# A change to a kernel

A Trainium2 kernel in raw Bass. Each change is traced through the code before it is run; then its result is given, and at the end why.

## The inputs

From the reference program:

~~~python
kernel_name = 'mk_seq_postln_d1_jaxref_r4_3dbb13'
~~~

The reference program's inputs, by name, type and shape:

~~~text
L0_attn_u: float32 [2, 2048, 256]
L0_attn_in_proj_w: float32 [256, 1288]
L0_attn_conv_weight: float32 [768, 1, 4]
L0_attn_conv_bias: float32 [768]
L0_attn_dt_bias: float32 [8]
L0_attn_A_log: float32 [8]
L0_attn_D_param: float32 [8]
L0_attn_norm_weight: float32 [512]
L0_attn_out_proj_w: float32 [512, 256]
L0_ffn_Wr: float32 [256, 8]
L0_ffn_W1: float32 [8, 256, 1024]
L0_ffn_b1: float32 [8, 1024]
L0_ffn_W2: float32 [8, 1024, 256]
L0_ffn_b2: float32 [8, 256]
~~~

## The kernel

This version passes the check below. Parts that the changes do not touch are left out, as marked.

~~~python
from contextlib import ExitStack
import numpy as np
import concourse.bass as bass
from concourse import mybir
ALU = mybir.AluOpType
ACT = mybir.ActivationFunctionType
AX = mybir.AxisListType.X
F32 = mybir.dt.float32
I32 = mybir.dt.int32
P = 128
NB, L, D = 2, 2048, 256
DI, NS, NH, HD = 512, 128, 8, 64
TAPS = 4
NPROJ = 2 * DI + 2 * NS + NH
XT_TILES = (DI + 2 * NS) // P
XD_TILES = DI // P
NE, FF = 8, 1024
EPS = 1e-5
T = NB * L
NC = T // P
BLOCKS = T // P + NE
LATE = 3
KD, KF, KI = D // P, FF // P, DI // P
M_ID, M_LE, M_GT, M_LT = range(4)
N_MASKS = 4
CW = N_MASKS * P + BLOCKS + NE + NC + P
FILLS = 7
CONV = (TAPS - 1) * XT_TILES
SP_STEPS = 20
TABLES = 2
ROUTE_ONEHOT = 8
def constants():
    k, m = np.arange(P)[:, None], np.arange(P)[None, :]
    masks = [k == m, k <= m, k > m, k < m]
    c, rest = np.zeros((P, CW), np.float32), N_MASKS * P
    for n, mask in enumerate(masks):
        c[:, n * P:(n + 1) * P] = mask
    c[:, rest:rest + BLOCKS] = np.arange(BLOCKS)
    c[:, rest + BLOCKS:rest + BLOCKS + NE] = NE - np.arange(NE)
    chunk = np.arange(NC)
    c[:, rest + BLOCKS + NE:CW - P] = (chunk % NB) * L + (chunk // NB) * P + k + 1
    c[:, CW - P:] = np.arange(P)
    return c
def wait(eng, sem, n):
    if not isinstance(n, int) or n > 0:
        eng.wait_ge(sem, n)
def settled(eng, turns):
    eng.sem_inc(turns, 1)
def edge(eng, sem, c, n):
    if isinstance(c, int):
        wait(eng, sem, n)
def on(c):
    return not isinstance(c, int) or 0 <= c < NC
def mamba_steps(eng, step, first):
    peeled, lag = 8, 6
    for t in range(first, peeled):
        step(t, t % 2)
    with eng.Fori(peeled // 2, NC // 2 - 1) as j:
        for par in range(2):
            step(2 * j + par, par)
    for t in range(NC - 2, NC + lag):
        step(t, t % 2)
def pre_steps(eng, pair_step):
    for pair in range(4):
        pair_step(pair, pair)
    with eng.Fori(1, NC // 8) as q:
        for r in range(4):
            pair_step(4 * q + r, r)
def block_steps(eng, step, first, last, before=None):
    for i in range(first, 8):
        step(i, i % 4, None)
    with eng.Fori(2, BLOCKS // 4 - 1) as j:
        held = before(j) if before else None
        for r in range(4):
            step(4 * j + r, r, held)
    for i in range(BLOCKS - 4, last):
        step(i, i % 4, None)
def build(nc, u, in_proj_w, conv_w, conv_b, dt_bias, a_log, d_param, norm_w, out_proj_w,
          wr, w1, b1, w2, b2, consts, out):
    x1_rows = nc.dram_tensor("x1_rows", [T + 1, D], F32, kind="Internal").ap()
    ctx = ExitStack()
    with ctx:
        wsize = KD * FF + KF * D
        wtotal = NE * wsize
        arena = ctx.enter_context(nc.sbuf_tensor("arena", [P, 53100], F32))
        at = [0]
        def carve(*shape):
            n = int(np.prod(shape))
            v = arena[:, at[0]:at[0] + n]
            at[0] += n
            if len(shape) == 2:
                v = v.rearrange("p (a b) -> p a b", a=shape[0])
            elif len(shape) == 3:
                v = v.rearrange("p (a b c) -> p a b c", a=shape[0], b=shape[1])
            return v
# ... lines 96 to 100 left out
        ident = masks[:, M_ID, :]
# ... lines 102 to 106 left out
        half_neg = carve(2)
        logits = carve(NC, NE)
        wr_sb = carve(KD, NE)
# ... lines 110 to 138 left out
        GT = 4
# ... lines 140 to 145 left out
        w_in = carve(KD, NPROJ)
        w_out = carve(KI, D)
# ... lines 148 to 159 left out
        uT = [carve(KD, P) for _ in range(2)]
        u_res = [carve(D) for _ in range(2)]
        xs = [carve(XT_TILES, P) for _ in range(2)]
        zs = [carve(DI) for _ in range(2)]
        xdt = [carve(NH, HD) for _ in range(2)]
        state = [carve(NH, HD) for _ in range(2)]
        sdec = [carve(NH, HD) for _ in range(2)]
        y = [carve(NH, HD) for _ in range(2)]
        yT = carve(KI, P)
        x1T = carve(KD, P)
        cbm = [carve(P) for _ in range(2)]
        b_sb = [carve(P) for _ in range(2)]
        ssq = carve(2)
        rms = carve(2)
        bst = [carve(6) for _ in range(2)]
        mv = [carve(2) for _ in range(2)]
# ... lines 176 to 181 left out
        xdd = [carve(NH, HD) for _ in range(2)]
# ... lines 183 to 185 left out
        em = [carve(NH, P) for _ in range(2)]
        junk = carve(DI)
        touch = carve(1)
# ... lines 189 to 199 left out
        bank = [ctx.enter_context(nc.psum_tensor(f"bank{n}", [P, 512], F32)) for n in range(8)]
        def sem(name):
            return ctx.enter_context(nc.semaphore(name))
# ... lines 203 to 209 left out
        s_pool_turns, s_dve_turns, s_sp_turns = sem("pool_turns"), sem("dve_turns"), sem("sp_turns")
# ... lines 211 to 222 left out
        s_ures = [sem(f"u_res_loaded{n}") for n in range(2)]
        s_x1st = [sem(f"x1_stored{n}") for n in range(2)]
        q_table = sem("table_touched")
        q_ut, q_ute = sem("u_and_x1_transposed"), sem("uT_and_x1T_ready")
        q_inx, q_xbe, q_tap, q_halo = sem("xbc_product"), sem("xbc_ready"), sem("last_tap_ready"), sem("halo_copied")
        q_conv, q_silx = sem("conv_steps"), sem("xs_ready")
        q_inz, q_silz = sem("z_product"), sem("zs_ready")
        q_xt, q_xte = sem("x_transposed"), sem("x_ready")
        q_bc, q_be, q_cbm = sem("b_and_cb"), sem("b_ready"), sem("cb_masked")
        q_ub, q_seg, q_exp, q_m = sem("a_mask_ready"), sem("segment_sums"), sem("decay_ready"), sem("m_ready")
        q_xdt, q_xdd, q_xd = sem("xdt_ready"), sem("xdd_ready"), sem("xD_ready")
        q_y, q_yv, q_sq = sem("y_products"), sem("y_steps"), sem("y_squared")
        q_st, q_sd, q_s = sem("state_product"), sem("state_decayed"), sem("state_updated")
        q_rms, q_yt, q_yte = sem("rms_steps"), sem("y_transposed"), sem("yT_ready")
        q_op, q_r, q_rstd, q_x1 = sem("out_product"), sem("residual_steps"), sem("rstd_steps"), sem("x1_ready")
        q_lg, q_lge = sem("logit_product"), sem("logits_ready")
# ... lines 239 to 247 left out
        def chunk_rows(c, par):
            return (c - par) * (P // 2) + par * L
        def heads(all_chunks, c, n=HD):
            return (all_chunks[:, bass.ds(c, 1), :].rearrange("p o h -> p (o h)").unsqueeze(2)
                    .broadcast_to([P, NH, n]))
        block = ctx.enter_context(nc.Block())
        @block.sync
        def _(sp):
            sp.dma_start(w_in[:, :, :], in_proj_w.rearrange("(k p) n -> p k n", p=P)).then_inc(s_param, 16)
            sp.dma_start(cst, consts).then_inc(s_const, 16)
            sp.dma_start(dtb_row, dt_bias.partition_broadcast(P)).then_inc(s_param, 16)
            sp.dma_start(negA, a_log.partition_broadcast(P)).then_inc(s_param, 16)
            def load_pair(pair, r):
                wait(sp, s_pre_t, pair - 3)
                sp.dma_start(pre_u[r], u[:, bass.ds(pair * P, P), :].rearrange("b p d -> p b d")).then_inc(s_pre_u[r], 16)
            pre_steps(sp, load_pair)
            sp.dma_start(w_out[:, :, :], out_proj_w.rearrange("(k p) n -> p k n", p=P)).then_inc(s_param2, 16)
            sp.dma_start(nw_col, norm_w).then_inc(s_param2, 16)
            sp.dma_start(cw_sb[:, :, :], conv_w).then_inc(s_param2, 16)
            sp.dma_start(cb_sb, conv_b).then_inc(s_param2, 16)
            sp.dma_start(d_row, d_param.partition_broadcast(P)).then_inc(s_param2, 16)
            sp.dma_start(wr_sb[:, :, :], wr.rearrange("(k p) e -> p k e", p=P)).then_inc(s_param2, 16)
            sp.wait_ge(s_fill, 1)
            sp.dma_start(x1_rows[T:T + 1, :], zrow[0:1, :]).then_inc(s_zrow, 16)
            def step(t, par):
                if on(t - 5):
                    wait(sp, q_x1, t - 4)
                    settled(sp, s_sp_turns)
                    sp.dma_start(x1_rows[bass.ds(chunk_rows(t - 5, 1 - par), P), :], u_res[1 - par]
                                 ).then_inc(s_x1st[1 - par], 16)
                if on(t + 2):
                    wait(sp, q_ut, t + 1)
                    c = t + 2
                    sp.dma_start(u_in[par], u[par, bass.ds((c - par) * (P // 2), P), :]).then_inc(s_uin[par], 16)
                c, p = t - 3, 1 - par
                if on(c):
                    if not isinstance(t, int) or t >= 5:
                        wait(sp, q_ut, t + 2)
                    wait(sp, s_x1st[p], 8 * (c - 2 - p) + 16)
                    settled(sp, s_sp_turns)
                    sp.dma_start(u_res[p], u[p, bass.ds((c - p) * (P // 2), P), :]).then_inc(s_ures[p], 16)
            mamba_steps(sp, step, -2)
            sp.wait_ge(q_lge, NC)
            sp.wait_ge(q_s, NC)
            sp.wait_ge(q_x1, NC)
            sp.wait_ge(q_sq, NC)
# ... lines 294 to 301 left out
        def _(pool):
            pool.memset(zrow, 0.0).then_inc(s_fill, 1)
            pool.memset(ones, 1.0).then_inc(s_fill, 1)
            pool.memset(half_neg, -0.5).then_inc(s_fill, 1)
            pool.memset(state[0][:, :, :], 0.0).then_inc(s_fill, 1)
            pool.memset(state[1][:, :, :], 0.0).then_inc(s_fill, 1)
            for par in range(2):
                pool.memset(xbc[par][:, :, 0:TAPS - 1], 0.0).then_inc(s_fill, 1)
# ... lines 310 to 314 left out
            def step(t, par):
                c, p = t - 1, 1 - par
                if on(c):
                    wait(pool, q_xte, c + 1)
                    wait(pool, q_st, c - 1)
                    pool.tensor_tensor(xdd[p], x_sb[p], heads(dd_all, c), ALU.mult).then_inc(q_xdd, 1)
                    wait(pool, q_yv, 4 * (c - 1))
                    pool.tensor_tensor(xD[p], x_sb[p], d_row.unsqueeze(2).broadcast_to([P, NH, HD]),
                                       ALU.mult).then_inc(q_xd, 1)
                c, p = t, par
                if on(c):
                    wait(pool, q_seg, c - 1)
                    pool.tensor_tensor(ub[p], heads(a_all, c, P), masks[:, M_LE, :].unsqueeze(1)
                                       .broadcast_to([P, NH, P]), ALU.mult).then_inc(q_ub, 1)
                c, p = t - 2, par
                if on(c):
                    wait(pool, q_s, c - 1)
                    pool.tensor_tensor(sdec[p], state[p], heads(cd_all, c), ALU.mult).then_inc(q_sd, 1)
                c, p = t - 3, 1 - par
                if on(c):
                    wait(pool, q_sq, c + 1)
                    wait(pool, q_r, 3 * (c - 2) + 1)
                    settled(pool, s_pool_turns)
                    pool.tensor_scalar(rms[:, p:p + 1], ssq[:, p:p + 1], 1.0 / DI, EPS, ALU.mult, ALU.add
                                       ).then_inc(q_rms, 1)
                    wait(pool, q_rms, 2 * c + 1)
                    pool.tensor_tensor(rms[:, p:p + 1], rms[:, p:p + 1], half_neg[:, 0:1], ALU.pow).then_inc(q_rms, 1)
                c, p = t - 4, par
                if on(c):
                    wait(pool, q_r, 3 * c + 3)
                    wait(pool, q_x1, c - 1)
                    settled(pool, s_pool_turns)
                    pool.tensor_scalar(rstd[:, p:p + 1], mv[p][:, 1:2], EPS, None, ALU.add).then_inc(q_rstd, 1)
                    wait(pool, q_rstd, 2 * c + 1)
                    pool.tensor_tensor(rstd[:, p:p + 1], rstd[:, p:p + 1], half_neg[:, 0:1], ALU.pow
                                       ).then_inc(q_rstd, 1)
            mamba_steps(pool, step, 0)
            pool.wait_ge(s_route, 1)
# ... lines 353 to 356 left out
            def bstep(i, r, held):
                ok = lambda k: not isinstance(k, int) or 0 <= k < BLOCKS
                if ok(i + 2):
                    c, q = i + 2, (r + 2) % 4
                    wait(pool, g_y, c - 3)
                    pool.tensor_copy(idx_col[q], idx_i[:, bass.ds(c, 1)]).then_inc(g_idx, 1)
                    wait(pool, g_idx, c + 1)
                    settled(pool, s_pool_turns)
# ... lines 365 to 367 left out
                if ok(i - 1):
# ... lines 369 to 372 left out
                    settled(pool, s_pool_turns)
                    pool.tensor_scalar(rstd2[p][:, 0:1], mv2[p][:, 1:2], EPS, None, ALU.add).then_inc(g_rs, 1)
                    wait(pool, g_rs, 2 * c + 1)
                    pool.tensor_tensor(rstd2[p][:, 1:2], rstd2[p][:, 0:1], half_neg[:, 0:1], ALU.pow
                                       ).then_inc(g_rs, 1)
                if ok(i - 2):
                    c, q = i - 2, (r - 2) % 4
                    wait(pool, g_out[q], 4 * (c - q))
                    pool.tensor_copy(idx_out[q], idx_i[:, bass.ds(c, 1)]).then_inc(g_oidx, 1)
                    wait(pool, g_oidx, c + 1)
                    wait(pool, g_y, c + 1)
# ... lines 384 to 390 left out
        def _(pe):
            pe.wait_ge(s_const, 16)
            pe.wait_ge(s_param, 48)
            def pre_pair(pair, r):
# ... lines 395 to 397 left out
                for b in range(NB):
                    for k in range(KD):
                        mm = pe.transpose(bank[p][:, (b * KD + k) * P:(b * KD + k + 1) * P],
                                          pre_u[r][:, b, k * P:(k + 1) * P], ident)
                mm.then_inc(s_pre_t, 1)
                pe.wait_ge(s_pre_ev, pair + 1)
                for b in range(NB):
                    for k in range(KD):
                        mm = pe.matmul(bank[2][:, bass.ds(pair * (NB * NH) + b * NH, NH)],
                                       pre_uT[p][:, b * KD + k, :], w_in[:, k, NPROJ - NH:NPROJ],
                                       start=(k == 0), stop=(k == KD - 1))
                mm.then_inc(s_pre_dt, 1)
            pre_steps(pe, pre_pair)
            pe.wait_ge(s_sp, SP_STEPS)
            flat = lambda v: v.rearrange("p c h -> p (c h)")
            pe.wait_ge(s_fill, FILLS)
            pe.matmul(bank[3][:, 0:NC * NH], masks[:, M_LE, :], flat(a_all), start=True, stop=True)
            pe.matmul(bank[4][:, 0:NC * NH], masks[:, M_GT, :], flat(a_all), start=True, stop=True)
            pe.matmul(bank[5][:, 0:NC * NH], ones, flat(a_all), start=True, stop=True).then_inc(s_sums, 1)
            pe.wait_ge(s_pre, 1)
            pe.wait_ge(s_sumx, 3)
            pe.wait_ge(s_param2, 96)
            pe.wait_ge(s_wout, 1)
            def turn(c, behind):
                return min(c + behind, NC) if isinstance(c, int) else c + behind
            def step(t, par):
                c, p = t - 1, 1 - par
                if on(c):
                    wait(pe, q_yte, c - 2)
                    edge(pe, q_silz, c, c)
                    for k in range(KD):
                        mm = pe.matmul(bank[2][:, :], uT[p][:, k, :], w_in[:, k, 0:DI], start=(k == 0), stop=(k == KD - 1))
                    mm.then_inc(q_inz, 1)
                c, p = t, par
                if on(c):
                    wait(pe, q_ute, c + 1)
                    wait(pe, q_tap, c)
                    for m in range(XT_TILES):
                        lo = DI + m * P
                        for k in range(KD):
                            mm = pe.matmul(bank[m // 3][:, (m % 3) * P:(m % 3 + 1) * P], w_in[:, k, lo:lo + P],
                                           uT[p][:, k, :], start=(k == 0), stop=(k == KD - 1))
                    mm.then_inc(q_inx, 1)
                c, p = t - 1, 1 - par
                if on(c):
                    wait(pe, q_ub, c + 1)
                    wait(pe, q_yv, 4 * (c - 2) + 2)
                    edge(pe, q_exp, c, c)
                    for n in range(2):
                        mm = pe.matmul(bank[5 + n][:, :], masks[:, M_GT, :],
                                       ub[p][:, 4 * n:4 * n + 4, :].rearrange("p h l -> p (h l)"), start=True, stop=True)
                    mm.then_inc(q_seg, 1)
                    wait(pe, q_silx, c + 1)
                    wait(pe, q_s, c - 1)
                    edge(pe, q_xte, c, c)
                    for m in range(XD_TILES):
                        mm = pe.transpose(bank[4][:, m * P:(m + 1) * P], xs[p][:, m, :], ident)
                    mm.then_inc(q_xt, 1)
                    wait(pe, q_lge, c - 5)
                    edge(pe, q_be, c, c)
                    edge(pe, q_cbm, c, c)
                    pe.transpose(bank[7][:, 0:P], xs[p][:, XD_TILES, :], ident)
                    pe.matmul(bank[7][:, P:2 * P], xs[p][:, XD_TILES, :], xs[p][:, XD_TILES + 1, :],
                              start=True, stop=True).then_inc(q_bc, 1)
                c, p = t - 4, par
                if on(c):
                    wait(pe, q_yte, c + 1)
                    wait(pe, q_r, 3 * (c - 1) + 1)
                    for k in range(KI):
                        mm = pe.matmul(bank[3][:, 0:D], yT[:, k, :], w_out[:, k, :], start=(k == 0), stop=(k == KI - 1))
                    mm.then_inc(q_op, 1)
                c, p = t - 3, 1 - par
                if on(c):
                    wait(pe, q_yv, 4 * c + 4)
                    wait(pe, q_silz, turn(c, 3))
                    edge(pe, q_yte, c, c)
                    yf = y[p].rearrange("p h d -> p (h d)")
                    for k in range(KI):
                        mm = pe.transpose(bank[2][:, k * P:(k + 1) * P], yf[:, k * P:(k + 1) * P], ident)
                    mm.then_inc(q_yt, 1)
                c, p = t - 2, par
                if on(c):
                    wait(pe, q_m, c + 1)
                    wait(pe, q_xdt, c + 1)
                    wait(pe, q_exp, turn(c, 2))
                    edge(pe, q_yv, c, 4 * (c - 1) + 2)
                    for h in range(NH):
                        pe.matmul(bank[5][:, h * HD:(h + 1) * HD], em[p][:, h, :], xdt[p][:, h, :], start=True, stop=True)
                    wait(pe, q_s, c - 1)
                    pe.matmul(bank[6][:, :], xs[p][:, XD_TILES + 1, :], state[p].rearrange("p h d -> p (h d)"),
                              start=True, stop=True).then_inc(q_y, 1)
                    wait(pe, q_xdd, c + 1)
                    wait(pe, q_be, c + 1)
                    wait(pe, q_xte, turn(c, 2))
                    edge(pe, q_s, c, c)
                    pe.matmul(bank[4][:, :], b_sb[p], xdd[p].rearrange("p h d -> p (h d)"),
                              start=True, stop=True).then_inc(q_st, 1)
                c, p = t - 6, par
                if on(c):
                    wait(pe, q_ute, t + 1)
                    wait(pe, q_be, turn(c, 6))
                    wait(pe, q_cbm, turn(c, 6))
                    edge(pe, q_lge, c, c)
                    for k in range(KD):
                        mm = pe.matmul(bank[7][:, 0:NE], x1T[:, k, :], wr_sb[:, k, :], start=(k == 0), stop=(k == KD - 1))
                    mm.then_inc(q_lg, 1)
                if on(t + 1) or on(t - 5):
                    edge(pe, q_ute, t, t + 1)
                    if on(t):
                        wait(pe, q_tap, t + 1)
                    if on(t + 1):
                        wait(pe, s_uin[1 - par], 8 * (t + par) + 16)
                        for k in range(KD):
                            mm = pe.transpose(bank[0][:, k * P:(k + 1) * P], u_in[1 - par][:, k * P:(k + 1) * P], ident)
                    if on(t - 5):
                        wait(pe, q_x1, t - 4)
                        for k in range(KD):
                            mm = pe.transpose(bank[0][:, D + k * P:D + (k + 1) * P], u_res[1 - par][:, k * P:(k + 1) * P],
                                              ident)
                    mm.then_inc(q_ut, 1)
            mamba_steps(pe, step, -1)
            pe.wait_ge(s_rv, ROUTE_ONEHOT)
            pe.wait_ge(q_lge, NC)
            pe.matmul(bank[0][:, 0:NC * NE], masks[:, M_LT, :], flat(onehot), start=True, stop=True)
            pe.matmul(bank[1][:, 0:NC * NE], ones, flat(onehot), start=True, stop=True).then_inc(s_rp, 1)
            for c in range(NC):
                if c % GT == 0:
                    pe.wait_ge(s_ohs, 3 * (c // GT + 1))
                mm = pe.matmul(bank[2][:, 0:2 * BLOCKS], oh_slot[:, c % GT, :], oh_blk[:, :, c % GT, :],
                               start=(c == 0), stop=(c == NC - 1))
                if c % GT == GT - 1:
                    mm.then_inc(s_inv, 1)
            pe.wait_ge(s_route, 1)
            pe.wait_ge(s_early, 32 * (NE - LATE))
            pe.wait_ge(s_late, 32 * LATE + 32)
            def experts(j):
                return [pe.value_load(eb_i[0:1, bass.ds(4 * j + r, 1)], min_val=0, max_val=NE - 1)
                        for r in range(-1, 4)]
            def bstep(i, r, held):
                ok = lambda k: not isinstance(k, int) or 0 <= k < BLOCKS
                def expert(k, n):
                    if held is not None:
                        return held[n + 1]
                    return pe.value_load(eb_i[0:1, k:k + 1], min_val=0, max_val=NE - 1)
                if ok(i + 1):
# ... lines 543 to 545 left out
                    for k in range(KD):
                        mm = pe.transpose(bank[0][:, k * P:(k + 1) * P], xg[q][:, k * P:(k + 1) * P], ident)
                    mm.then_inc(g_xt, 1)
                if ok(i - 1):
# ... lines 550 to 552 left out
                    for k in range(KF):
                        mm = pe.transpose(bank[3 + k // 4][:, (k % 4) * P:(k % 4 + 1) * P],
                                          h_sb[p][:, k * P:(k + 1) * P], ident)
                    mm.then_inc(g_ht, 1)
                if ok(i):
# ... lines 558 to 561 left out
                    for n in range(2):
                        for k in range(KD):
                            mm = pe.matmul(bank[(1, 6)[p] + n][:, :], xgT[p][:, k, :],
                                           w1_sb[:, bass.ds(e, 1), k, n * 512:(n + 1) * 512]
                                           .rearrange("p o f -> p (o f)"), start=(k == 0), stop=(k == KD - 1))
                        mm.then_inc(g_w1, 1)
                if ok(i - 1):
# ... lines 569 to 572 left out
                    for k in range(KF):
                        mm = pe.matmul(bank[5][:, 0:D], hT[:, k, :], w2_sb[:, bass.ds(e, 1), k, :]
                                       .rearrange("p o d -> p (o d)"), start=(k == 0), stop=(k == KF - 1))
                    mm.then_inc(g_w2, 1)
            block_steps(pe, bstep, -1, BLOCKS + 1, experts)
        @block.scalar
        def _(act):
            act.wait_ge(s_param, 48)
            act.activation(negA, negA, ACT.Exp).then_inc(s_negA, 1)
            def pre_pair(pair, r):
                act.wait_ge(s_pre_t, pair + 1)
                wait(act, s_pre_dt, pair - 1)
                act.copy(pre_uT[r % 2].rearrange("p k t -> p (k t)"), bank[r % 2][:, :]).then_inc(s_pre_ev, 1)
            pre_steps(act, pre_pair)
            for e in range(NE - LATE):
                act.dma_start(w1_sb[:, e, :, :], w1[e].rearrange("(k p) f -> p k f", p=P)).then_inc(s_early, 16)
                act.dma_start(w2_sb[:, e, :, :], w2[e].rearrange("(k p) d -> p k d", p=P)).then_inc(s_early, 16)
            act.wait_ge(s_sp, 2)
            act.activation(dta, dta, ACT.Exp, scale=-1.0).then_inc(s_spx, 1)
            act.wait_ge(s_sums, 1)
            flat = lambda v: v.rearrange("p c h -> p (c h)")
            act.activation(flat(e_all), bank[3][:, 0:NC * NH], ACT.Exp).then_inc(s_sumx, 1)
            act.activation(flat(dd_all), bank[4][:, 0:NC * NH], ACT.Exp).then_inc(s_sumx, 1)
            act.activation(flat(cd_all), bank[5][:, 0:NC * NH], ACT.Exp).then_inc(s_sumx, 1)
            act.wait_ge(s_pre, 1)
            act.wait_ge(s_fill, FILLS)
            def step(t, par):
                c, p = t - 1, 1 - par
                if on(c):
                    wait(act, q_inz, c + 1)
                    wait(act, q_yv, 4 * (c - 1))
                    act.activation(zs[p], bank[2][:, :], ACT.Silu).then_inc(q_silz, 1)
                if on(t):
                    wait(act, q_table, TABLES * t)
                    act.activation(touch, half_neg[:, 0:1], ACT.Exp).then_inc(q_table, 1)
                c, p = t, par
                if on(c):
                    wait(act, q_inx, c + 1)
                    wait(act, q_halo, c - 1)
                    for n in range(2):
                        act.copy(xbc[p][:, 3 * n:3 * n + 3, TAPS - 1:], bank[n][:, 0:3 * P]
                                 .rearrange("p (m t) -> p m t", m=3)).then_inc(q_xbe, 1)
                    wait(act, q_silx, c - 1)
                    for m in range(XT_TILES):
                        mm = act.activation(cv[p][:, m, :], bank[m // 3][:, (m % 3) * P:(m % 3 + 1) * P], ACT.Identity,
                                            bias=cb_sb[:, m:m + 1], scale=cw_sb[:, m, TAPS - 1:TAPS])
                    mm.then_inc(q_tap, 1)
                c, p = t - 1, 1 - par
                if on(c):
                    wait(act, q_seg, c + 1)
                    wait(act, q_y, c - 1)
                    for n in range(2):
                        mm = act.activation(em[p][:, 4 * n:4 * n + 4, :].rearrange("p h l -> p (h l)"), bank[5 + n][:, :],
                                            ACT.Exp)
                    mm.then_inc(q_exp, 1)
                c, p = t - 1, 1 - par
                if on(c):
                    wait(act, q_xt, c + 1)
                    wait(act, q_xdt, c - 1)
                    wait(act, q_xd, c - 1)
                    act.copy(x_sb[p].rearrange("p h d -> p (h d)"), bank[4][:, :]).then_inc(q_xte, 1)
                    wait(act, q_bc, c + 1)
                    wait(act, q_st, c - 1)
                    wait(act, q_cbm, c + 1)
                    act.copy(b_sb[p], bank[7][:, 0:P]).then_inc(q_be, 1)
                c, p = t - 3, 1 - par
                if on(c):
                    wait(act, q_yt, c + 1)
                    wait(act, q_op, c)
                    act.copy(yT.rearrange("p k t -> p (k t)"), bank[2][:, :]).then_inc(q_yte, 1)
                c, p = t - 3, 1 - par
                if on(c):
                    wait(act, q_yv, 4 * c + 4)
                    wait(act, q_rms, 2 * (c - 1))
                    wait(act, q_sq, c)
                    act.activation(junk, y[p].rearrange("p h d -> p (h d)"), ACT.Square,
                                   accum_out=ssq[:, p:p + 1]).then_inc(q_sq, 1)
                if on(t):
                    wait(act, q_table, TABLES * t + 1)
                    act.activation(touch, half_neg[:, 0:1], ACT.Silu).then_inc(q_table, 1)
                if on(t + 1) or on(t - 5):
                    wait(act, q_ut, t + 2)
                    if on(t - 5):
                        wait(act, q_lg, t - 5)
                        mm = act.copy(x1T.rearrange("p k t -> p (k t)"), bank[0][:, D:2 * D])
                    if on(t + 1):
                        mm = act.copy(uT[1 - par].rearrange("p k t -> p (k t)"), bank[0][:, 0:D])
                    mm.then_inc(q_ute, 1)
                c, p = t, par
                if on(c):
                    wait(act, q_conv, CONV * c + CONV)
                    wait(act, q_y, c - 1)
                    act.activation(xs[p], cv[p], ACT.Silu).then_inc(q_silx, 1)
            mamba_steps(act, step, -1)
            act.wait_ge(s_rv, 2)
            act.activation(ex, lt, ACT.Exp).then_inc(s_rx, 1)
            act.wait_ge(s_route, 1)
            def bstep(i, r, held):
                ok = lambda k: not isinstance(k, int) or 0 <= k < BLOCKS
                if ok(i + 1):
                    c, p = i + 1, (r + 1) % 2
                    wait(act, g_xt, c + 1)
                    wait(act, g_w1, 2 * (c - 1))
                    act.copy(xgT[p].rearrange("p k t -> p (k t)"), bank[0][:, 0:D]).then_inc(g_xte, 1)
                if ok(i - 1):
                    c, p = i - 1, (r - 1) % 2
                    wait(act, g_ht, c + 1)
                    wait(act, g_w2, c)
                    for n in range(2):
                        act.copy(hT[:, 4 * n:4 * n + 4, :].rearrange("p k t -> p (k t)"), bank[3 + n][:, :]).then_inc(g_hte, 1)
                if ok(i):
                    c, p = i, r % 2
# ... lines 685 to 691 left out
        def _(dve):
            dve.wait_ge(s_pre_dt, NC // 2)
            n = [0]
            def sp_step(ins):
                n[0] += 1
                ins.then_inc(s_sp, 1)
                dve.wait_ge(s_sp, n[0])
# ... lines 699 to 718 left out
            dve.wait_ge(s_param2, 96)
            for k in range(KI):
                mm = dve.tensor_scalar(w_out[:, k, :], w_out[:, k, :], nw_col[:, k:k + 1], None, ALU.mult)
            mm.then_inc(s_wout, 1)
            dve.wait_ge(s_sumx, 3)
            dve.wait_ge(s_pre, 1)
            dve.wait_ge(s_fill, FILLS)
            def step(t, par):
                c, p = t - 1, 1 - par
                if on(c):
                    wait(dve, q_bc, c + 1)
                    dve.tensor_tensor(cbm[p], bank[7][:, P:2 * P], masks[:, M_LE, :], ALU.mult).then_inc(q_cbm, 1)
                c, p = t, par
                if on(c):
                    wait(dve, q_tap, c + 1)
                    for k in range(TAPS - 1):
                        for m in range(XT_TILES):
# ... lines 736 to 738 left out
                            dve.scalar_tensor_tensor(out=cv[p][:, m, :], in0=src, scalar=cw_sb[:, m, k:k + 1],
                                                     in1=cv[p][:, m, :], op0=ALU.mult, op1=ALU.add).then_inc(q_conv, 1)
                    wait(dve, q_conv, CONV * c + CONV)
                    dve.tensor_copy(xbc[p][:, :, 0:TAPS - 1], xbc[p][:, :, P:P + TAPS - 1]).then_inc(q_halo, 1)
                c, p = t - 1, 1 - par
                if on(c):
                    wait(dve, q_xte, c + 1)
                    wait(dve, q_y, c - 1)
                    dve.tensor_tensor(xdt[p], x_sb[p], heads(dt_all, c), ALU.mult).then_inc(q_xdt, 1)
                    wait(dve, q_exp, c + 1)
                    wait(dve, q_cbm, c + 1)
                    dve.tensor_tensor(em[p], em[p], cbm[p].unsqueeze(1).broadcast_to([P, NH, P]),
                                      ALU.mult).then_inc(q_m, 1)
                c, p = t - 4, par
                if on(c):
                    wait(dve, q_op, c + 1)
                    wait(dve, q_rms, 2 * c + 2)
                    wait(dve, s_ures[p], 8 * (c - p) + 16)
                    dve.scalar_tensor_tensor(out=u_res[p], in0=bank[3][:, 0:D], scalar=rms[:, p:p + 1], in1=u_res[p],
                                             op0=ALU.mult, op1=ALU.add).then_inc(q_r, 1)
                    wait(dve, q_r, 3 * c + 1)
                    dve.bn_stats(bst[p], u_res[p]).then_inc(q_r, 1)
                    wait(dve, q_r, 3 * c + 2)
                    wait(dve, q_rstd, 2 * (c - 1))
                    settled(dve, s_dve_turns)
                    dve.bn_aggr(mv[p], bst[p]).then_inc(q_r, 1)
                c, p = t - 2, par
                if on(c):
                    wait(dve, q_y, c + 1)
                    wait(dve, q_yt, c - 1)
                    wait(dve, q_sq, c - 1)
                    dve.tensor_tensor(y[p], bank[6][:, :].rearrange("p (h d) -> p h d", h=NH), heads(e_all, c),
                                      ALU.mult).then_inc(q_yv, 1)
                    wait(dve, q_yv, 4 * c + 1)
                    dve.tensor_tensor(y[p], bank[5][:, :].rearrange("p (h d) -> p h d", h=NH), y[p],
                                      ALU.add).then_inc(q_yv, 1)
                    wait(dve, q_yv, 4 * c + 2)
                    wait(dve, q_xd, c + 1)
                    dve.tensor_tensor(y[p], y[p], xD[p], ALU.add).then_inc(q_yv, 1)
                    wait(dve, q_yv, 4 * c + 3)
                    wait(dve, q_silz, c + 1)
                    dve.tensor_tensor(y[p].rearrange("p h d -> p (h d)"), y[p].rearrange("p h d -> p (h d)"), zs[p],
                                      ALU.mult).then_inc(q_yv, 1)
                    wait(dve, q_st, c + 1)
                    wait(dve, q_sd, c + 1)
                    dve.tensor_tensor(state[p], bank[4][:, :].rearrange("p (h d) -> p h d", h=NH), sdec[p],
                                      ALU.add).then_inc(q_s, 1)
                c, p = t - 6, par
                if on(c):
                    wait(dve, q_lg, c + 1)
                    dve.tensor_copy(logits[:, bass.ds(c, 1), :].rearrange("p o e -> p (o e)"), bank[7][:, 0:NE]
                                    ).then_inc(q_lge, 1)
                c, p = t - 4, par
                if on(c):
                    wait(dve, q_rstd, 2 * c + 2)
                    dve.tensor_scalar(u_res[p], u_res[p], mv[p][:, 0:1], rstd[:, p:p + 1], ALU.subtract,
                                      ALU.mult).then_inc(q_x1, 1)
            mamba_steps(dve, step, 0)
            dve.wait_ge(q_lge, NC)
            dve.wait_ge(q_x1, NC)
            r = [0]
            def rv(ins):
                r[0] += 1
                ins.then_inc(s_rv, 1)
                dve.wait_ge(s_rv, r[0])
            over_e = lambda v: v.unsqueeze(2).broadcast_to([P, NC, NE])
            mx, sm, prob, ms, pos, slot, blk, blk_id, tmp = (small[:, k, :] for k in range(9))
            tmp_i, slot_i, blk_i = (small[:, k, :].bitcast(I32) for k in range(9, 12))
            rv(dve.tensor_reduce(mx, logits, AX, ALU.max))
            rv(dve.tensor_tensor(lt, logits, over_e(mx), ALU.subtract))
            dve.wait_ge(s_rx, 1)
            rv(dve.tensor_reduce(sm, ex, AX, ALU.add))
            rv(dve.tensor_reduce(mx, ex, AX, ALU.max))
            rv(dve.tensor_tensor(lt, ex, over_e(mx), ALU.is_equal))
# ... lines 813 to 821 left out
            while d < NC:
                rv(dve.tensor_copy(pref[1 - a][:, 0:d, :], pref[a][:, 0:d, :]))
                rv(dve.tensor_tensor(pref[1 - a][:, d:, :], pref[a][:, d:, :], pref[a][:, :NC - d, :], ALU.add))
                a, d = 1 - a, 2 * d
            blocks_i, blocks, end0, end1, start = (tiny[:, k, :] for k in range(5))
            rv(dve.tensor_scalar(blocks, pref[a][:, NC - 1, :], float(P - 1), None, ALU.add))
            rv(dve.tensor_copy(blocks_i.bitcast(I32), blocks))
            rv(dve.tensor_scalar(blocks_i.bitcast(I32), blocks_i.bitcast(I32), 7, None, ALU.logical_shift_right))
# ... lines 830 to 881 left out
            def experts(j):
                return [dve.value_load(eb_i[0:1, bass.ds(4 * j + r, 1)], min_val=0, max_val=NE - 1)
                        for r in range(-1, 4)]
            def bstep(i, r, held):
                ok = lambda k: not isinstance(k, int) or 0 <= k < BLOCKS
                def expert(k, n):
                    if held is not None:
                        return held[n + 1]
                    return dve.value_load(eb_i[0:1, k:k + 1], min_val=0, max_val=NE - 1)
                if ok(i):
                    c, p = i, r % 2
                    e = expert(c, r)
                    for n in range(2):
                        wait(dve, g_w1, 2 * c + n + 1)
                        wait(dve, g_h, 2 * (c - 1))
                        dve.tensor_tensor(hp[p][:, n * 512:(n + 1) * 512], bank[(1, 6)[p] + n][:, :],
                                          b1_rep[:, bass.ds(e, 1), n * 512:(n + 1) * 512].rearrange("p o f -> p (o f)"),
                                          ALU.add).then_inc(g_hb, 1)
                if ok(i - 1):
                    c, q, p = i - 1, (r - 1) % 4, (r - 1) % 2
# ... lines 902 to 904 left out
                    dve.tensor_tensor(yo[q], bank[5][:, 0:D], b2_rep[:, bass.ds(e, 1), :].rearrange("p o d -> p (o d)"),
                                      ALU.add).then_inc(g_r, 1)
                    wait(dve, g_r, 4 * c + 1)
                    dve.scalar_tensor_tensor(out=yo[q], in0=yo[q], scalar=prob_blk[:, bass.ds(c, 1)], in1=xg[q],
                                             op0=ALU.mult, op1=ALU.add).then_inc(g_r, 1)
                    wait(dve, g_r, 4 * c + 2)
                    dve.bn_stats(st2[p], yo[q]).then_inc(g_r, 1)
                    wait(dve, g_r, 4 * c + 3)
                    wait(dve, g_rs, 2 * (c - 1))
                    settled(dve, s_dve_turns)
                    dve.bn_aggr(mv2[p], st2[p]).then_inc(g_r, 1)
                if ok(i - 1):
                    c, q, p = i - 1, (r - 1) % 4, (r - 1) % 2
# ... lines 918 to 921 left out
_INS = ["L0_attn_u", "L0_attn_in_proj_w", "L0_attn_conv_weight", "L0_attn_conv_bias", "L0_attn_dt_bias",
        "L0_attn_A_log", "L0_attn_D_param", "L0_attn_norm_weight", "L0_attn_out_proj_w",
        "L0_ffn_Wr", "L0_ffn_W1", "L0_ffn_b1", "L0_ffn_W2", "L0_ffn_b2"]
def kernel(**inputs):
# ... lines 926 to 930 left out
    for name in _INS:
# ... lines 932 to 938 left out
        args.append(nc.dram_tensor(f"in_{name}", a.shape, mybir.dt.from_np(a.dtype), kind="ExternalInput").ap())
    arrays["in_constants"] = constants()
    args.append(nc.dram_tensor("in_constants", (P, CW), F32, kind="ExternalInput").ap())
    out = nc.dram_tensor("out", (T, D), F32, kind="ExternalOutput").ap()
# ... lines 943 to 946 left out
~~~

## The check

Each version is built for the chip and then run in the instruction-level simulator with its race detector on. The run must end, and the outputs must be finite and agree with the reference within bounds. A version can fail by a data race, a semaphore race, a deadlock, NaN or inf, wrong values, a read of memory that it has not written, or a refusal by the build. The simulator fills memory that was never written with NaN and refuses most reads of bytes that still belong to an earlier tile.

## Change 1, to the kernel above

~~~diff
--- before.py
+++ after.py
@@ -27,7 +27,6 @@
 FILLS = 7
 CONV = (TAPS - 1) * XT_TILES
 SP_STEPS = 20
-TABLES = 2
 ROUTE_ONEHOT = 8
 def constants():
     k, m = np.arange(P)[:, None], np.arange(P)[None, :]
@@ -421,13 +420,6 @@
             def turn(c, behind):
                 return min(c + behind, NC) if isinstance(c, int) else c + behind
             def step(t, par):
-                c, p = t - 1, 1 - par
-                if on(c):
-                    wait(pe, q_yte, c - 2)
-                    edge(pe, q_silz, c, c)
-                    for k in range(KD):
-                        mm = pe.matmul(bank[2][:, :], uT[p][:, k, :], w_in[:, k, 0:DI], start=(k == 0), stop=(k == KD - 1))
-                    mm.then_inc(q_inz, 1)
                 c, p = t, par
                 if on(c):
                     wait(pe, q_ute, c + 1)
@@ -453,54 +445,16 @@
                     for m in range(XD_TILES):
                         mm = pe.transpose(bank[4][:, m * P:(m + 1) * P], xs[p][:, m, :], ident)
                     mm.then_inc(q_xt, 1)
-                    wait(pe, q_lge, c - 5)
-                    edge(pe, q_be, c, c)
-                    edge(pe, q_cbm, c, c)
+                    wait(pe, q_be, c)
+                    wait(pe, q_cbm, c)
                     pe.transpose(bank[7][:, 0:P], xs[p][:, XD_TILES, :], ident)
                     pe.matmul(bank[7][:, P:2 * P], xs[p][:, XD_TILES, :], xs[p][:, XD_TILES + 1, :],
                               start=True, stop=True).then_inc(q_bc, 1)
-                c, p = t - 4, par
-                if on(c):
-                    wait(pe, q_yte, c + 1)
-                    wait(pe, q_r, 3 * (c - 1) + 1)
-                    for k in range(KI):
-                        mm = pe.matmul(bank[3][:, 0:D], yT[:, k, :], w_out[:, k, :], start=(k == 0), stop=(k == KI - 1))
-                    mm.then_inc(q_op, 1)
-                c, p = t - 3, 1 - par
-                if on(c):
-                    wait(pe, q_yv, 4 * c + 4)
-                    wait(pe, q_silz, turn(c, 3))
-                    edge(pe, q_yte, c, c)
-                    yf = y[p].rearrange("p h d -> p (h d)")
-                    for k in range(KI):
-                        mm = pe.transpose(bank[2][:, k * P:(k + 1) * P], yf[:, k * P:(k + 1) * P], ident)
-                    mm.then_inc(q_yt, 1)
-                c, p = t - 2, par
-                if on(c):
-                    wait(pe, q_m, c + 1)
-                    wait(pe, q_xdt, c + 1)
-                    wait(pe, q_exp, turn(c, 2))
-                    edge(pe, q_yv, c, 4 * (c - 1) + 2)
-                    for h in range(NH):
-                        pe.matmul(bank[5][:, h * HD:(h + 1) * HD], em[p][:, h, :], xdt[p][:, h, :], start=True, stop=True)
-                    wait(pe, q_s, c - 1)
-                    pe.matmul(bank[6][:, :], xs[p][:, XD_TILES + 1, :], state[p].rearrange("p h d -> p (h d)"),
-                              start=True, stop=True).then_inc(q_y, 1)
-                    wait(pe, q_xdd, c + 1)
-                    wait(pe, q_be, c + 1)
-                    wait(pe, q_xte, turn(c, 2))
-                    edge(pe, q_s, c, c)
-                    pe.matmul(bank[4][:, :], b_sb[p], xdd[p].rearrange("p h d -> p (h d)"),
-                              start=True, stop=True).then_inc(q_st, 1)
-                c, p = t - 6, par
-                if on(c):
-                    wait(pe, q_ute, t + 1)
-                    wait(pe, q_be, turn(c, 6))
-                    wait(pe, q_cbm, turn(c, 6))
-                    edge(pe, q_lge, c, c)
+                    wait(pe, q_yte, c - 2)
+                    edge(pe, q_silz, c, c)
                     for k in range(KD):
-                        mm = pe.matmul(bank[7][:, 0:NE], x1T[:, k, :], wr_sb[:, k, :], start=(k == 0), stop=(k == KD - 1))
-                    mm.then_inc(q_lg, 1)
+                        mm = pe.matmul(bank[2][:, :], uT[p][:, k, :], w_in[:, k, 0:DI], start=(k == 0), stop=(k == KD - 1))
+                    mm.then_inc(q_inz, 1)
                 if on(t + 1) or on(t - 5):
                     edge(pe, q_ute, t, t + 1)
                     if on(t):
@@ -515,6 +469,51 @@
                             mm = pe.transpose(bank[0][:, D + k * P:D + (k + 1) * P], u_res[1 - par][:, k * P:(k + 1) * P],
                                               ident)
                     mm.then_inc(q_ut, 1)
+                c, p = t - 4, par
+                if on(c):
+                    wait(pe, q_yte, c + 1)
+                    wait(pe, q_r, 3 * (c - 1) + 1)
+                    wait(pe, q_lge, c - 2)
+                    for k in range(KI):
+                        mm = pe.matmul(bank[3][:, 0:D], yT[:, k, :], w_out[:, k, :], start=(k == 0), stop=(k == KI - 1))
+                    mm.then_inc(q_op, 1)
+                c, p = t - 6, par
+                if on(c):
+                    wait(pe, q_ute, t + 1)
+                    edge(pe, q_lge, c, c)
+                    if isinstance(t, int):
+                        wait(pe, q_r, 3 * min(t - 5, NC - 1) + 1)
+                    for k in range(KD):
+                        mm = pe.matmul(bank[3][:, D:D + NE], x1T[:, k, :], wr_sb[:, k, :], start=(k == 0), stop=(k == KD - 1))
+                    mm.then_inc(q_lg, 1)
+                c, p = t - 2, par
+                if on(c):
+                    wait(pe, q_m, c + 1)
+                    wait(pe, q_xdt, c + 1)
+                    wait(pe, q_exp, turn(c, 2))
+                    edge(pe, q_yv, c, 4 * (c - 1) + 2)
+                    for h in range(NH):
+                        pe.matmul(bank[5][:, h * HD:(h + 1) * HD], em[p][:, h, :], xdt[p][:, h, :], start=True, stop=True)
+                    wait(pe, q_s, c - 1)
+                    pe.matmul(bank[6][:, :], xs[p][:, XD_TILES + 1, :], state[p].rearrange("p h d -> p (h d)"),
+                              start=True, stop=True).then_inc(q_y, 1)
+                c, p = t - 3, 1 - par
+                if on(c):
+                    wait(pe, q_yv, 4 * c + 4)
+                    wait(pe, q_silz, turn(c, 3))
+                    edge(pe, q_yte, c, c)
+                    yf = y[p].rearrange("p h d -> p (h d)")
+                    for k in range(KI):
+                        mm = pe.transpose(bank[2][:, k * P:(k + 1) * P], yf[:, k * P:(k + 1) * P], ident)
+                    mm.then_inc(q_yt, 1)
+                c, p = t - 2, par
+                if on(c):
+                    wait(pe, q_xdd, c + 1)
+                    wait(pe, q_be, c + 1)
+                    wait(pe, q_xte, turn(c, 2))
+                    edge(pe, q_s, c, c)
+                    pe.matmul(bank[4][:, :], b_sb[p], xdd[p].rearrange("p h d -> p (h d)"),
+                              start=True, stop=True).then_inc(q_st, 1)
             mamba_steps(pe, step, -1)
             pe.wait_ge(s_rv, ROUTE_ONEHOT)
             pe.wait_ge(q_lge, NC)
@@ -597,13 +596,8 @@
             act.wait_ge(s_pre, 1)
             act.wait_ge(s_fill, FILLS)
             def step(t, par):
-                c, p = t - 1, 1 - par
-                if on(c):
-                    wait(act, q_inz, c + 1)
-                    wait(act, q_yv, 4 * (c - 1))
-                    act.activation(zs[p], bank[2][:, :], ACT.Silu).then_inc(q_silz, 1)
                 if on(t):
-                    wait(act, q_table, TABLES * t)
+                    wait(act, q_table, t)
                     act.activation(touch, half_neg[:, 0:1], ACT.Exp).then_inc(q_table, 1)
                 c, p = t, par
                 if on(c):
@@ -635,11 +629,11 @@
                     wait(act, q_st, c - 1)
                     wait(act, q_cbm, c + 1)
                     act.copy(b_sb[p], bank[7][:, 0:P]).then_inc(q_be, 1)
-                c, p = t - 3, 1 - par
-                if on(c):
-                    wait(act, q_yt, c + 1)
-                    wait(act, q_op, c)
-                    act.copy(yT.rearrange("p k t -> p (k t)"), bank[2][:, :]).then_inc(q_yte, 1)
+                c, p = t - 1, 1 - par
+                if on(c):
+                    wait(act, q_inz, c + 1)
+                    wait(act, q_yv, 4 * (c - 1))
+                    act.activation(zs[p], bank[2][:, :], ACT.Silu).then_inc(q_silz, 1)
                 c, p = t - 3, 1 - par
                 if on(c):
                     wait(act, q_yv, 4 * c + 4)
@@ -647,9 +641,6 @@
                     wait(act, q_sq, c)
                     act.activation(junk, y[p].rearrange("p h d -> p (h d)"), ACT.Square,
                                    accum_out=ssq[:, p:p + 1]).then_inc(q_sq, 1)
-                if on(t):
-                    wait(act, q_table, TABLES * t + 1)
-                    act.activation(touch, half_neg[:, 0:1], ACT.Silu).then_inc(q_table, 1)
                 if on(t + 1) or on(t - 5):
                     wait(act, q_ut, t + 2)
                     if on(t - 5):
@@ -658,6 +649,11 @@
                     if on(t + 1):
                         mm = act.copy(uT[1 - par].rearrange("p k t -> p (k t)"), bank[0][:, 0:D])
                     mm.then_inc(q_ute, 1)
+                c, p = t - 3, 1 - par
+                if on(c):
+                    wait(act, q_yt, c + 1)
+                    wait(act, q_op, c)
+                    act.copy(yT.rearrange("p k t -> p (k t)"), bank[2][:, :]).then_inc(q_yte, 1)
                 c, p = t, par
                 if on(c):
                     wait(act, q_conv, CONV * c + CONV)
@@ -749,19 +745,6 @@
                     wait(dve, q_cbm, c + 1)
                     dve.tensor_tensor(em[p], em[p], cbm[p].unsqueeze(1).broadcast_to([P, NH, P]),
                                       ALU.mult).then_inc(q_m, 1)
-                c, p = t - 4, par
-                if on(c):
-                    wait(dve, q_op, c + 1)
-                    wait(dve, q_rms, 2 * c + 2)
-                    wait(dve, s_ures[p], 8 * (c - p) + 16)
-                    dve.scalar_tensor_tensor(out=u_res[p], in0=bank[3][:, 0:D], scalar=rms[:, p:p + 1], in1=u_res[p],
-                                             op0=ALU.mult, op1=ALU.add).then_inc(q_r, 1)
-                    wait(dve, q_r, 3 * c + 1)
-                    dve.bn_stats(bst[p], u_res[p]).then_inc(q_r, 1)
-                    wait(dve, q_r, 3 * c + 2)
-                    wait(dve, q_rstd, 2 * (c - 1))
-                    settled(dve, s_dve_turns)
-                    dve.bn_aggr(mv[p], bst[p]).then_inc(q_r, 1)
                 c, p = t - 2, par
                 if on(c):
                     wait(dve, q_y, c + 1)
@@ -783,13 +766,26 @@
                     wait(dve, q_sd, c + 1)
                     dve.tensor_tensor(state[p], bank[4][:, :].rearrange("p (h d) -> p h d", h=NH), sdec[p],
                                       ALU.add).then_inc(q_s, 1)
+                c, p = t - 4, par
+                if on(c):
+                    wait(dve, q_op, c + 1)
+                    wait(dve, q_rms, 2 * c + 2)
+                    wait(dve, s_ures[p], 8 * (c - p) + 16)
+                    dve.scalar_tensor_tensor(out=u_res[p], in0=bank[3][:, 0:D], scalar=rms[:, p:p + 1], in1=u_res[p],
+                                             op0=ALU.mult, op1=ALU.add).then_inc(q_r, 1)
                 c, p = t - 6, par
                 if on(c):
                     wait(dve, q_lg, c + 1)
-                    dve.tensor_copy(logits[:, bass.ds(c, 1), :].rearrange("p o e -> p (o e)"), bank[7][:, 0:NE]
+                    dve.tensor_copy(logits[:, bass.ds(c, 1), :].rearrange("p o e -> p (o e)"), bank[3][:, D:D + NE]
                                     ).then_inc(q_lge, 1)
                 c, p = t - 4, par
                 if on(c):
+                    wait(dve, q_r, 3 * c + 1)
+                    dve.bn_stats(bst[p], u_res[p]).then_inc(q_r, 1)
+                    wait(dve, q_r, 3 * c + 2)
+                    wait(dve, q_rstd, 2 * (c - 1))
+                    settled(dve, s_dve_turns)
+                    dve.bn_aggr(mv[p], bst[p]).then_inc(q_r, 1)
                     wait(dve, q_rstd, 2 * c + 2)
                     dve.tensor_scalar(u_res[p], u_res[p], mv[p][:, 0:1], rstd[:, p:p + 1], ALU.subtract,
                                       ALU.mult).then_inc(q_x1, 1)
~~~

### Trace

1. Hunks in order.
- `TABLES` removed.
- PE: z product (bank[2], `q_inz`) moves from the top of the step to after the B/CB pair.
- PE: bank[7] writes lose `q_lge >= c - 5`; the `q_be` and `q_cbm` edges become waits.
- PE: the new tail order is `q_ut` transposes, out product (new `q_lge >= c - 2`), logits (now `bank[3][:, D:D + NE]`, integer-only `q_r` wait), y products, y transpose, state product.
- ACT: the zs Silu moves after the b copy; `q_table` waits on `t`; the second touch is removed; the yT copy moves after the `q_ute` copies.
- DVE: the residual moves after the state update; the logits copy reads bank[3]; `bn_stats` and `bn_aggr` move after it.

2. `q_table` has one increment per step, and `wait(act, q_table, t)` needs the t earlier touches. No printed line still uses `TABLES`. `bank[3][:, 256:264]` fp32 fits in 512 columns.

3. Order within step t.
PE: inx(t), seg(t-1), xt(t-1), bc(t-1), inz(t-1), ut, op(t-4), lg(t-6), y(t-2), yt(t-3), st(t-2).
ACT: touch, xbe/tap(t), exp(t-1), xte, be, silz(t-1), sq(t-3), ute, yte(t-3), silx(t).
DVE: cbm(t-1), conv(t), xdt/m(t-1), yv(t-2), s(t-2), r1(t-4), lge(t-6), stats(t-4), x1(t-4).
The peeled steps run to t=7, the loop covers t=8..29, and the tail covers t=30..37.

4. Is there a cycle within a step?
- PE ut needs `q_tap >= t+1` (ACT tap(t), after inx(t)) and `q_x1 >= t-4`, which is x1(t-5) of step t-1.
- op needs yte(t-4), r1(t-5) and `q_lge >= t-6` (lge(t-7)), all of step t-1.
- lg needs `q_ute >= t+1`. The copy of step s brings the count to s+2, so this is step t-1.
- y(t-2) needs `q_exp >= t`, which is exp(t-1), after seg(t-1).
- yt(t-3) needs `q_silz >= t`, which is silz(t-1). That needs inz(t-1), be (bc, cbm) and yv(t-3): inz and bc are earlier in PE's order, cbm(t-1) comes first in DVE step t and needs bc, and yv(t-3) is in the previous step.
- st needs `q_xte >= t`, which is xte(t-1), after xt.
- inz(t-1) needs `q_yte >= t-3`, which is yte(t-4), the end of ACT step t-1, after yt of PE step t-1.
- ACT silx(t) needs conv(t) and y(t-2). DVE conv comes before yv.
- DVE r1 needs op and rms(t-4) of Pool step t-1. Pool rstd(t-4) needs stats(t-4), and x1 follows.
- At t=37, op is off and `min(32, 31)` gives `q_r >= 94`, which is r1(31). That is reachable.

The waits form no cycle.

5. bank[2]: inz(t-1) writes after yte(t-4) has read. silz reads after `q_inz`. yt(t-3) waits `q_silz >= turn(c, 3)`. In the tail, `edge(pe, q_yte, c, c)` covers consecutive transposes. The bank alternates cleanly.

6. bank[7] now holds only B and CB, guarded by `q_be >= c` and `q_cbm >= c`. ACT's read follows `q_cbm >= c + 1`. The dropped `q_lge` wait guarded the logits, which have left this bank.

7. `uT[p]`: inz(t-1) reads `uT[1-par]`, and ACT ute of step t overwrites it after `wait(act, q_ut, t + 2)`. The increment sits on a transpose issued after inz. The Trainium skill, "TensorE: Matmul & The Clock Gate", states that matmuls start and end in program order, so the read is complete.

For bank[0], inx(t) waits `q_ute >= t+1`, and ut waits `q_tap >= t+1`. tap follows the xbe copies as in the passing code.

For `x1T`, lg(t-6) reads the copy of step t-1, and ACT overwrites only after `wait(act, q_lg, t - 5)`. That wait names exactly lg(t-6).

8. bank[5], bank[6] and bank[4]: seg(t-1) waits yv step 2 of chunk t-3, xt waits `q_s >= t-2`, and y waits `q_exp`. The waits are unchanged and still name the last readers.

`yT`: yte(t-3) waits `q_op >= t-3`, which is op(t-4), the reader of the previous contents.

9. bank[3] now has two tenants. In step t, PE writes columns 0:256 (op) and then 256:264 (lg). DVE reads 0:256 (r1) and then 256:264 (lge).

The same bytes are checked first.
- op(c) waits `q_r >= 3*(c-1)+1`, so r1(c-1) has read.
- lg(t-6) against lge(t-7): in the loop `edge` is silent, but op in front waits `q_lge >= c - 2` = t-6 increments, which includes lge(t-7). In the tail the edge does it.
- lge waits `q_lg >= c + 1`.

No byte range is shared unordered. `start=True` on lg clears only written-bits, after op's group is complete, so the values stand.

10. Next is the bank as a whole: is lg(t-6)'s write ordered against r1(t-4)'s read?

r1(t-4) is released by `wait(dve, q_op, c + 1)`, plus `q_rms` and `s_ures` and DVE's queue position.

lg is the next PE group after op. Its waits are `q_ute >= t+1`, the `q_lge` edge, and `q_r >= 3 * min(t - 5, NC - 1) + 1`.
- At t=6 that is `q_r >= 4`, which is r1(1). The concurrent reader is r1(2), count 7.
- At t=8..29 there is no `q_r` wait at all.

So lg does not wait for r1(t-4). The open question is whether r1 waits for lg indirectly.

11. DVE reaches r1(t-4) only after yv(t-2) and s(t-2) of the same step. Those wait `q_y >= c + 1` and `q_st >= c + 1`, and both increments sit on PE matmuls issued after lg(t-6). The Trainium skill, "PSUM — Partial Sum Buffer", states that matmuls complete in program order. It also states that the ScalarE, VectorE and GpSimdE queues are strict FIFO.

Hence lg(t-6) has completed before r1(t-4) starts whenever `on(t-2)`, that is t ≤ 33. This closes t=6..33, and it explains the DVE reorder.

12. The tail needs a separate look.

At t=34, `on(32)` is false, so DVE's step has no yv and no s block. DVE step 34 begins with r1(30): `q_op >= 31`, `q_rms >= 62` (Pool step 33), and `s_ures[0]`. None of these depends on lg(28).

PE at t=34 issues op(30), then lg(28) with three waits:
- `q_ute >= 35`
- `q_lge >= 28`
- `q_r >= 3*min(29,31)+1 = 88`, which is r1(29), done in step 33

r1(30) is count 91. The wait is one chunk short of the reader that op(30) has just released. PE writes `bank[3][:, 256:264]` while DVE may read `bank[3][:, 0:256]`, on all 128 partitions, with no order either way.

At t=35 the same holds for lg(29) (`q_r >= 91`) against r1(31) (count 94). rms(31) depends on sq(31) and yv(31) of step 33, not on lg(29). At t=36 and t=37, `q_r >= 94` covers r1(31).

13. The PSUM page defines a collision per bank × quadrant between two engines, disjoint columns included. The check counts a PSUM bank conflict as a data race.

14. The rest of the DVE reorder: stats(t-4) waits `3*c+1`, `3*c+2` and `q_rstd >= 2*(c-1)` as before, and x1 waits `2*c+2`. The `q_r` increments keep the order r1, stats, aggr, three per chunk, so Pool's counts hold.

15. Weighing: there is no deadlock, no uninitialised read and no new space. The bank[3] sharing is ordered through `q_y` and `q_st` up to t=33. At t=34 and t=35 that chain is absent, and the `q_r` wait names the previous chunk. The missing order is in the program on every schedule, though the bytes are disjoint. The version would pass only if the detector tracked bytes alone. The forecast is a PSUM bank conflict on bank[3] between the logits matmul and the residual read in the tail.

Verdict before the run: it fails with a data race (chance of passing: 22 in 100).

### Result

The version failed with a data race.

~~~text
PsumBankConflict: PSUM bank conflict (core 0): DVE READ(bank3) and the earlier PE WRITE(bank3) both use PSUM bank 3, partitions 0-31, and nothing orders them: the earlier instruction is PE instruction #1585 and engine DVE is only synchronized with PE instructions through #1583.
Prior Instruction I-2201 :  PE Matmult out=[dt.float32@bank3_set+256:[[512, 128], [1, 8]]] in=[dt.float32@arena_set+33882:[[53100, 128], [1, 8]], dt.float32@arena_set+47916:[[53100, 128], [1, 128]]] start_tensor_calc=False stop_tensor_calc=True tile_size=(128, 128) tile_position=(0, 0)  update:S[logit_product]++1
Current Instruction I-6003 : DVE TensorScalarPtr wait:S[u_res_loaded0]>=256 out=[dt.float32@arena_set+40108:[[53100, 128], [1, 256]]] in=[dt.float32@bank3_set:[[512, 128], [1, 256]], dt.float32@arena_set+48558:[[53100, 128], [1, 1]], dt.float32@arena_set+40108:[[53100, 128], [1, 256]]] op0=AluOpType.mult reverse0=False op1=AluOpType.add reverse1=False apply_transpose=False is_tensor_scalar_addr=False is_scalar_tensor_tensor=True is_tensor_tensor_scan=False negate_second_output=False  update:S[residual_steps]++1
~~~

## Trying a fix

Step 12 found it. The read's `S[u_res_loaded0]>=256` gives c=30, step 34; PE #1585 is the second matmul of lg(28), and DVE's sync through #1583 is op(30). The wait must name r1(t-4) once `on(t - 2)` is false; earlier, that would deadlock.

~~~diff
--- before.py
+++ after.py
@@ -483,5 +483,5 @@
                     edge(pe, q_lge, c, c)
                     if isinstance(t, int):
-                        wait(pe, q_r, 3 * min(t - 5, NC - 1) + 1)
+                        wait(pe, q_r, 3 * min(t - 4 if t >= NC + 2 else t - 5, NC - 1) + 1)
                     for k in range(KD):
                         mm = pe.matmul(bank[3][:, D:D + NE], x1T[:, k, :], wr_sb[:, k, :], start=(k == 0), stop=(k == KD - 1))
~~~

At t=34 and 35 the logits matmul now waits for `q_r` 91 and 94, the residual reads of chunks 30 and 31. Those reads need only the out product issued ahead, earlier RMS steps and loads, so no cycle appears. Through t=33 the old count stays, since r1 there waits for later PE work. At t=36 and 37 the count remains 94. The remaining risk is a hidden second fault in the reordered steps; none was found in the recount. Chance of passing: 88 in 100.

The patched version passed the check.

The passing run bears out the added order at t=34 and t=35; the patched version was not run on a chip. The patch cures the fault and gives up the overlap of those two logits groups with the residual reads. In the first try, "The wait must name r1(t-4)" is too strong: ordering the read after the logits write would also do. No other printed place needs mending.

## Why change 1 failed

The rule that decides the case comes from the message and agrees with the Trainium skill, "PSUM — Partial Sum Buffer": two engines that access one bank × quadrant with nothing ordering them conflict even on disjoint columns. An overlap on a chip would raise `PSUM_COLLISION` and could give wrong data (not run). Before the change the logits lay in bank[7], away from the out product in bank[3].

The trace in hindsight. Step 12 decided it, and step 11's chain holds through t=33. One label in step 12 is loose: sq(31) runs in ACT step 34 (`c = t - 3`), and only yv(31) belongs to step 33. Neither depends on the logits of chunk 29. The result settles the doubt of step 15: the detector goes by bank and partitions, not by bytes alone. The second conflict named, at t=35, was not reported in the failing run; the patched version orders that pair as well. The deciding steps rested on printed lines. Step 4 could not see lines 736 to 738 inside DVE's conv loop; the patched version, which only makes a PE wait ask for more in the tail, ran to its end and bears out that there is no cycle.

To carry over. When a change moves a second tenant into a PSUM bank, check each access by one engine against each access by another per bank × quadrant, two reads included, not per column range. Where the order comes through another block's wait, recheck it in the first and last steps where `on(c)` drops that block.
